# Separate completion semaphores for the low-order halves of the feed-forward hidden activation in a raw five-engine WKV plus FFN kernel

A Trainium2 kernel in raw Bass, reviewed for correctness before it was run.

## The reference

~~~python
import numpy as np
import jax
import jax.numpy as jnp
def _softmax(x, axis=-1):
    return jax.nn.softmax(x, axis=axis)
def _gelu(x):
    return jax.nn.gelu(x, approximate=True)
def _silu(x):
    return jax.nn.silu(x)
def _sigmoid(x):
    return jax.nn.sigmoid(x)
def _layernorm(x, axis=-1, eps=1e-05):
    m = jnp.mean(x, axis=axis, keepdims=True)
    v = jnp.var(x, axis=axis, keepdims=True)
    return (x - m) / jnp.sqrt(v + eps)
def _scatter_add(tgt, idx, src, axis=0):
    return tgt.at[idx].add(src)
def _segment_sum(src, seg, n):
    return jax.ops.segment_sum(src, seg, n)
kernel_name = 'mk_xattn_ffn_d1_seqx_r8_bc0f2d'
def setup_inputs(seed: int=0):
    np.random.seed(seed)
    _w = jnp.asarray
    def _rec_inputs():
        import jax
        import jax.numpy as jnp
        _rk = jax.random.key(seed)
        x = 0.000341 + 1 * jax.random.normal(jax.random.fold_in(_rk, 1), (16, 128, 256), jnp.float32)
        _lenS = 128 - jax.random.randint(jax.random.fold_in(_rk, 7), (16,), 0, max(1, 128 // 4) + 1, jnp.int32)
        _lenS2 = 128 - jax.random.randint(jax.random.fold_in(_rk, 8), (16,), 0, max(1, 128 // 4) + 1, jnp.int32)
        _ctx_2048P = jax.random.normal(jax.random.fold_in(_rk, 11), (16, 16, 256), jnp.float32)
        _ctx_2048c = jax.random.dirichlet(jax.random.fold_in(_rk, 511), 0.3 * jnp.ones((16,), jnp.float32), (16, 128))
        _ctx_2048t = jnp.einsum('bsk,bkd->bsd', _ctx_2048c, _ctx_2048P)
        _ctx_2048t = _ctx_2048t * jax.lax.rsqrt(jnp.mean(jnp.square(_ctx_2048t)) + 1e-12) * 0.953939
        ctx_2048 = -1.47943e-05 + 1.00017 * (_ctx_2048t + 0.3 * jax.random.normal(jax.random.fold_in(_rk, 611), (16, 128, 256), jnp.float32))
        return (x, ctx_2048)
    x, ctx_2048 = _rec_inputs()
    def _L0_xattn_setup():
        import jax, jax.numpy as jnp
        import numpy as np
        def _wkv(time_decay, time_first, k, v):
            w = -jnp.exp(time_decay)
            u = time_first
            B, T, C = k.shape
            aa = jnp.zeros((B, C), dtype=k.dtype)
            bb = jnp.zeros((B, C), dtype=k.dtype)
            pp = jnp.full((B, C), -1e+38, dtype=k.dtype)
            def step(carry, kv_t):
                aa, bb, pp = carry
                kt, vt = kv_t
                ww = u + kt
                q = jnp.maximum(pp, ww)
                e1 = jnp.exp(pp - q)
                e2 = jnp.exp(ww - q)
                y_t = (e1 * aa + e2 * vt) / (e1 * bb + e2)
                ww2 = pp + w
                q2 = jnp.maximum(ww2, kt)
                e1b = jnp.exp(ww2 - q2)
                e2b = jnp.exp(kt - q2)
                new_carry = (e1b * aa + e2b * vt, e1b * bb + e2b, q2)
                return (new_carry, y_t)
            ks = jnp.transpose(k, (1, 0, 2))
            vs = jnp.transpose(v, (1, 0, 2))
            _, ys = jax.lax.scan(step, (aa, bb, pp), (ks, vs))
            return jnp.transpose(ys, (1, 0, 2))
        key = jax.random.key(seed)
        k1, k2, k3, k4 = jax.random.split(key, 4)
        B, T, C = (8, 128, 256)
        return {'batch_size': B, 'seq_len': T, 'embedding_dim': C, 'time_decay': jax.random.normal(k1, (C,), dtype=jnp.float32), 'time_first': jax.random.normal(k2, (C,), dtype=jnp.float32), 'k': jax.random.normal(k3, (B, T, C), dtype=jnp.float32), 'v': jax.random.normal(k4, (B, T, C), dtype=jnp.float32)}
    _L0_xattn_all = _L0_xattn_setup()
    _L0_xattn_in = {k: v for k, v in _L0_xattn_all.items() if k in ('time_decay', 'time_first')}
    del _L0_xattn_all
    def _L0_ffn_setup():
        import jax, jax.numpy as jnp
        import numpy as np
        HIDDEN = 256
        INTER = 704
        B, S = (2, 256)
        def _ternary(key, shape):
            return jax.random.randint(key, shape, -1, 2).astype(jnp.float32)
        key = jax.random.key(seed)
        ks = jax.random.split(key, 7)
        x = jax.random.normal(ks[0], (B, S, HIDDEN), dtype=jnp.float32)
        gate_w = _ternary(ks[1], (INTER, HIDDEN))
        up_w = _ternary(ks[2], (INTER, HIDDEN))
        down_w = _ternary(ks[3], (HIDDEN, INTER))
        gate_s = jax.random.uniform(ks[4], (INTER,), minval=0.01, maxval=0.1, dtype=jnp.float32)
        up_s = jax.random.uniform(ks[5], (INTER,), minval=0.01, maxval=0.1, dtype=jnp.float32)
        down_s = jax.random.uniform(ks[6], (HIDDEN,), minval=0.01, maxval=0.1, dtype=jnp.float32)
        return {'x': x, 'gate_w': gate_w, 'up_w': up_w, 'down_w': down_w, 'gate_s': gate_s, 'up_s': up_s, 'down_s': down_s}
    _L0_ffn_all = _L0_ffn_setup()
    _L0_ffn_in = {k: v for k, v in _L0_ffn_all.items() if k in ('gate_w', 'up_w', 'down_w', 'gate_s', 'up_s', 'down_s')}
    del _L0_ffn_all
    return {'x': x, 'ctx_2048': ctx_2048, 'L0_xattn_time_decay': _L0_xattn_in['time_decay'], 'L0_xattn_time_first': _L0_xattn_in['time_first'], 'L0_ffn_gate_w': _L0_ffn_in['gate_w'], 'L0_ffn_up_w': _L0_ffn_in['up_w'], 'L0_ffn_down_w': _L0_ffn_in['down_w'], 'L0_ffn_gate_s': _L0_ffn_in['gate_s'], 'L0_ffn_up_s': _L0_ffn_in['up_s'], 'L0_ffn_down_s': _L0_ffn_in['down_s']}
def reference(x, ctx_2048, L0_xattn_time_decay, L0_xattn_time_first, L0_ffn_gate_w, L0_ffn_up_w, L0_ffn_down_w, L0_ffn_gate_s, L0_ffn_up_s, L0_ffn_down_s):
    import jax
    import jax.numpy as jnp
    def _L0_xattn_ref(batch_size, seq_len, embedding_dim, time_decay, time_first, k, v):
        import jax, jax.numpy as jnp
        import numpy as np
        def _wkv(time_decay, time_first, k, v):
            w = -jnp.exp(time_decay)
            u = time_first
            B, T, C = k.shape
            aa = jnp.zeros((B, C), dtype=k.dtype)
            bb = jnp.zeros((B, C), dtype=k.dtype)
            pp = jnp.full((B, C), -1e+38, dtype=k.dtype)
            def step(carry, kv_t):
                aa, bb, pp = carry
                kt, vt = kv_t
                ww = u + kt
                q = jnp.maximum(pp, ww)
                e1 = jnp.exp(pp - q)
                e2 = jnp.exp(ww - q)
                y_t = (e1 * aa + e2 * vt) / (e1 * bb + e2)
                ww2 = pp + w
                q2 = jnp.maximum(ww2, kt)
                e1b = jnp.exp(ww2 - q2)
                e2b = jnp.exp(kt - q2)
                new_carry = (e1b * aa + e2b * vt, e1b * bb + e2b, q2)
                return (new_carry, y_t)
            ks = jnp.transpose(k, (1, 0, 2))
            vs = jnp.transpose(v, (1, 0, 2))
            _, ys = jax.lax.scan(step, (aa, bb, pp), (ks, vs))
            return jnp.transpose(ys, (1, 0, 2))
        assert seq_len <= 128
        return _wkv(time_decay, time_first, k, v)
    def _L0_ffn_ref(x, gate_w, up_w, down_w, gate_s, up_s, down_s):
        import jax, jax.numpy as jnp
        import numpy as np
        HIDDEN = 256
        INTER = 704
        B, S = (2, 256)
        def _ternary(key, shape):
            return jax.random.randint(key, shape, -1, 2).astype(jnp.float32)
        b, s, h = x.shape
        xf = x.reshape(b * s, h)
        g = jnp.einsum('th,ih->ti', xf, gate_w) * gate_s
        u = jnp.einsum('th,ih->ti', xf, up_w) * up_s
        hdn = jax.nn.silu(g) * u
        out = jnp.einsum('ti,hi->th', hdn, down_w) * down_s
        return out.reshape(b, s, -1)
    x = x + _L0_xattn_ref(16, 128, 256, L0_xattn_time_decay, L0_xattn_time_first, _layernorm(x, axis=-1), ctx_2048)
    x = x + _L0_ffn_ref(_layernorm(x, axis=-1), L0_ffn_gate_w, L0_ffn_up_w, L0_ffn_down_w, L0_ffn_gate_s, L0_ffn_up_s, L0_ffn_down_s)
    return x
_drawn_inputs = setup_inputs
def setup_inputs(seed=0):
    import zlib
    import numpy as np
    out = dict(_drawn_inputs(seed))
    spreads = {}
    factors = {}
    for name, (base, spread) in spreads.items():
        noise = np.random.default_rng([zlib.crc32(name.encode()), seed]).standard_normal(out[name].shape)
        drawn = base * np.exp(spread * noise) if base else spread * noise
        out[name] = jnp.asarray(drawn.astype(out[name].dtype))
    for name, factor in factors.items():
        out[name] = (out[name] * factor).astype(out[name].dtype)
    return out
~~~

## The kernel before

This version failed with a semaphore race:

~~~text
SemaphoreRace: PE (I-1301) waits for semaphore $163 s_hl >= 11, which can be met by Pool (I-219) (incremented it to 11) and also by DVE (I-936) (incremented it to 12): on hardware the wait may pass after either.
~~~

~~~python
from contextlib import ExitStack
import concourse.bass as bass
from concourse import mybir
ALU = mybir.AluOpType
ACT = mybir.ActivationFunctionType
F32 = mybir.dt.float32
F32R = mybir.dt.float32r
I32 = mybir.dt.int32
AX_X = mybir.AxisListType.X
P = 128
B, T, C = 16, 128, 256
INTER = 704
CC = C // P
UB = 2
UT = UB * T
UNITS = B // UB
GU = 2
GT = GU * UT
GROUPS = UNITS // GU
SEG = CC * UB
PITCH = T + 1
FULL = INTER // P
REST = INTER - FULL * P
MC = FULL + 1
GUC = 2 * FULL + 1
EPS = 1e-5
F_MAX = 70.0
V_TD, V_TF, V_GS, V_US, V_DS = 0, CC, 2 * CC, 2 * CC + MC, 2 * CC + 2 * MC
V_N = V_DS + CC
assert 2 * REST == P and GT == 512
def build(nc, x_tok, x_ch, v_ch, w_gu, w_d, vecs, out_ch):
    with ExitStack() as ctx:
        def sb(name, shape, dt=F32):
            return ctx.enter_context(nc.sbuf_tensor(name, shape, dt))
        def psum(name, shape):
            return ctx.enter_context(nc.psum_tensor(name, shape, F32))
        def sem(name):
            return ctx.enter_context(nc.semaphore(name))
        xt = sb("xt", [P, B, C])
        xc = sb("xc", [P, CC, B * T])
        vc = sb("vc", [P, CC, B * T])
        wgu = sb("wgu", [P, CC * GUC * P])
        wgu_hi = sb("wgu_hi", [P, CC, GUC, P], F32R)
        wgu_lo = sb("wgu_lo", [P, CC, GUC, P], F32R)
        wd = sb("wd", [P, MC * C])
        wd_hi = sb("wd_hi", [P, MC, C], F32R)
        wd_lo = sb("wd_lo", [P, MC, C], F32R)
        vec = sb("vec", [P, V_N])
        ident = sb("ident", [P, P])
        ones = sb("ones", [P, 1])
        mhalf = sb("mhalf", [P, UB])
        decay = sb("decay", [P, SEG, PITCH])
        edc = sb("edc", [P, CC])
        dcol = sb("dcol", [P, CC])
        tfc = sb("tfc", [P, CC])
        nsc = sb("nsc", [P, CC])
        fcol = sb("fcol", [P, CC])
        wbits = sb("wbits", [P, 2], I32)
        wlow = sb("wlow", [P, 2], I32)
        wany = sb("wany", [P, 2])
        flag = sb("flag", [1, 2], I32)
        st1 = sb("st1", [P, UB, 6])
        mv1 = sb("mv1", [P, 2, UB, 2])
        ve1 = sb("ve1", [P, 2, UB])
        rs1 = sb("rs1", [P, 2, UB])
        kn = sb("kn", [P, 2, UB, C])
        ek = sb("ek", [P, 2, SEG, PITCH])
        pk = sb("pk", [P, 2, SEG, PITCH])
        sa = sb("sa", [P, SEG, PITCH])
        sbb = sb("sbb", [P, SEG, PITCH])
        num = sb("num", [P, 2, SEG, T])
        den = sb("den", [P, 2, SEG, T])
        lden = sb("lden", [P, SEG, T])
        rden = sb("rden", [P, 2, SEG, T])
        yk = sb("yk", [P, SEG, T])
        st2 = sb("st2", [P, UB, 6])
        mv2 = sb("mv2", [P, UB, 2])
        ve2 = sb("ve2", [P, UB])
        rs2 = sb("rs2", [P, UB])
        nb2 = sb("nb2", [P, UB])
        nt = sb("nt", [P, UB, C])
        xh = sb("xh", [P, 2, CC, GT], F32R)
        xl = sb("xl", [P, 2, CC, GT], F32R)
        sil = sb("sil", [P, 2, GT])
        h = sb("h", [P, 2, GT])
        hh = sb("hh", [P, FULL, GT], F32R)
        hl = sb("hl", [P, FULL, GT], F32R)
        hx = sb("hx", [P, GT], F32R)
        ps_k = psum("ps_k", [P, CC, UB, T])
        ps_x = psum("ps_x", [P, 512])
        ps_f = psum("ps_f", [P, 2, 2, GT])
        ps_d = psum("ps_d", [P, CC, GT])
        s_vec = sem("s_vec")
        s_xt = [sem(f"s_xt{g}") for g in range(GROUPS)]
        s_xc = [sem(f"s_xc{g}") for g in range(GROUPS)]
        s_vc = [sem(f"s_vc{g}") for g in range(GROUPS)]
        s_wgu, s_wd = sem("s_wgu"), sem("s_wd")
        s_out = sem("s_out")
        s_const = sem("s_const")
        s_ident = sem("s_ident")
        s_ones = sem("s_ones")
        s_zero = sem("s_zero")
        s_edc, s_dcol, s_tfc, s_f = sem("s_edc"), sem("s_dcol"), sem("s_tfc"), sem("s_f")
        s_decay = sem("s_decay")
        s_whi = sem("s_whi")
        s_wbits, s_wlow, s_wany, s_wcnt, s_flag = (sem(n) for n in ("s_wbits", "s_wlow", "s_wany", "s_wcnt", "s_flag"))
        s_wlo = sem("s_wlo")
        s_st1, s_mv1, s_ve1, s_rs1, s_kn = (sem(n) for n in ("s_st1", "s_mv1", "s_ve1", "s_rs1", "s_kn"))
        s_kT, s_ek, s_pk, s_pad = (sem(n) for n in ("s_kT", "s_ek", "s_pk", "s_pad"))
        s_sb, s_sa, s_den, s_num, s_ln, s_rd, s_yk, s_x1 = (sem(n) for n in (
            "s_sb", "s_sa", "s_den", "s_num", "s_ln", "s_rd", "s_yk", "s_x1"))
        s_x1T, s_st2, s_mv2, s_ve2, s_rs2, s_nb2, s_nt, s_nT, s_xh, s_xl = (sem(n) for n in (
            "s_x1T", "s_st2", "s_mv2", "s_ve2", "s_rs2", "s_nb2", "s_nt", "s_nT", "s_xh", "s_xl"))
        s_gu, s_sil, s_h, s_hh, s_hl, s_dn = (sem(n) for n in ("s_gu", "s_sil", "s_h", "s_hh", "s_hl", "s_dn"))
        s_fin = sem("s_fin")
        def unit_cols(u):
            return slice(u * UT, (u + 1) * UT)
        def unit_view(t, u):
            return t[:, :, unit_cols(u)].rearrange("p c (b t) -> p c b t", t=T)
        def seqs(t):
            return t.rearrange("p (c b) t -> p c b t", c=CC)
        block = ctx.enter_context(nc.Block())
        @block.sync
        def _(sp):
            def load_group(g):
                bs = slice(g * GU * UB, (g + 1) * GU * UB)
                ts = slice(g * GT, (g + 1) * GT)
                sp.dma_start(xt[:, bs, :], x_tok[bs, :, :].rearrange("b t c -> t b c")).then_inc(s_xt[g], 16)
                sp.dma_start(vc[:, :, ts], v_ch[:, ts].rearrange("(k p) n -> p k n", p=P)).then_inc(s_vc[g], 16)
                sp.dma_start(xc[:, :, ts], x_ch[:, ts].rearrange("(k p) n -> p k n", p=P)).then_inc(s_xc[g], 16)
            sp.dma_start(vec[:, :], vecs).then_inc(s_vec, 16)
            load_group(0)
            sp.dma_start(wgu[:, :], w_gu).then_inc(s_wgu, 16)
            sp.dma_start(wd[:, :], w_d).then_inc(s_wd, 16)
            for g in range(1, GROUPS):
                load_group(g)
            for g in range(GROUPS):
                for c in range(CC):
                    sp.wait_ge(s_fin, CC * g + c + 1)
                    sp.dma_start(out_ch[c * P:(c + 1) * P, g * GT:(g + 1) * GT],
                                 xc[:, c, g * GT:(g + 1) * GT]).then_inc(s_out, 16)
            sp.wait_ge(s_out, 16 * GROUPS * CC)
        @block.gpsimd
        def _(pool):
            nc.gpsimd.memset(mhalf[:, :], -0.5).then_inc(s_const, 1)
            nc.gpsimd.memset(ident[:, :], 0.0).then_inc(s_const, 1)
            pool.wait_ge(s_const, 2)
            nc.gpsimd.affine_select(out=ident[:, :], in_=ident[:, :], compare_op=ALU.not_equal, fill=1.0,
                                    base=0, pattern=[[-1, P]], channel_multiplier=1).then_inc(s_ident, 1)
            def rstd1(u):
                pool.wait_ge(s_ve1, u + 1)
                if u >= 2:
                    pool.wait_ge(s_kn, u - 1)
                nc.gpsimd.tensor_tensor(rs1[:, u % 2, :], ve1[:, u % 2, :], mhalf[:, :], ALU.pow).then_inc(s_rs1, 1)
            def weigh(u):
                pool.wait_ge(s_ek, u + 1)
                if u % GU == 0:
                    pool.wait_ge(s_vc[u // GU], 16)
                if u >= 2:
                    pool.wait_ge(s_num, u - 1)
                v = vc[:, :, unit_cols(u)].rearrange("p c (b t) -> p c b t", t=T)
                nc.gpsimd.tensor_tensor(seqs(pk[:, u % 2, :, 1:PITCH]), seqs(ek[:, u % 2, :, 1:PITCH]), v,
                                        ALU.mult).then_inc(s_pk, 1)
            def mix(u):
                pool.wait_ge(s_num, u + 1)
                pool.wait_ge(s_rd, u + 1)
                if u >= 1:
                    pool.wait_ge(s_x1, u)
                nc.gpsimd.tensor_tensor(yk[:, :, :], num[:, u % 2, :, :], rden[:, u % 2, :, :],
                                        ALU.mult).then_inc(s_yk, 1)
                if u % GU == 0:
                    pool.wait_ge(s_xc[u // GU], 16)
                pool.wait_ge(s_yk, u + 1)
                nc.gpsimd.tensor_tensor(unit_view(xc, u), unit_view(xc, u), seqs(yk[:, :, :]),
                                        ALU.add).then_inc(s_x1, 1)
            def rstd2(u):
                pool.wait_ge(s_ve2, u + 1)
                if u >= 1:
                    pool.wait_ge(s_nt, u)
                nc.gpsimd.tensor_tensor(rs2[:, :], ve2[:, :], mhalf[:, :], ALU.pow).then_inc(s_rs2, 1)
            def low(g, m):
                n = MC * g + m
                pool.wait_ge(s_hh, n + 1)
                if g >= 1:
                    pool.wait_ge(s_dn, n - MC + 1)
                nc.gpsimd.tensor_tensor(hl[:, m, :], h[:, m % 2, :], hh[:, m, :].bitcast(F32),
                                        ALU.subtract).then_inc(s_hl, 1)
            PLAN.gpsimd(rstd1=rstd1, weigh=weigh, mix=mix, rstd2=rstd2, low=low)
        @block.scalar
        def _(act):
            act.wait_ge(s_vec, 16)
            nc.scalar.activation(edc[:, :], vec[:, V_TD:V_TD + CC], ACT.Exp).then_inc(s_edc, 1)
            act.wait_ge(s_edc, 1)
            nc.scalar.activation(dcol[:, :], edc[:, :], ACT.Exp, scale=-1.0).then_inc(s_dcol, 1)
            act.wait_ge(s_tfc, 2)
            nc.scalar.activation(fcol[:, :], tfc[:, :], ACT.Exp).then_inc(s_f, 1)
            def expk(u):
                act.wait_ge(s_kT, u + 1)
                if u >= 2:
                    act.wait_ge(s_num, u - 1)
                for c in range(CC):
                    last = nc.scalar.activation(ek[:, u % 2, c * UB:(c + 1) * UB, 1:PITCH], ps_k[:, c, :, :],
                                                ACT.Exp, bias=nsc[:, c:c + 1])
                last.then_inc(s_ek, 1)
            def recip(u):
                act.wait_ge(s_den, u + 1)
                if u >= 1:
                    act.wait_ge(s_rd, u)
                nc.scalar.activation(lden[:, :, :], den[:, u % 2, :, :], ACT.Ln).then_inc(s_ln, 1)
                act.wait_ge(s_ln, u + 1)
                if u >= 2:
                    act.wait_ge(s_yk, u - 1)
                nc.scalar.activation(rden[:, u % 2, :, :], lden[:, :, :], ACT.Exp, scale=-1.0).then_inc(s_rd, 1)
            def norm2(u):
                act.wait_ge(s_nb2, u + 1)
                if u >= 1:
                    act.wait_ge(s_nT, u)
                for b in range(UB):
                    last = nc.scalar.activation(nt[:, b, :], ps_x[:, b * C:(b + 1) * C], ACT.Identity,
                                                scale=rs2[:, b:b + 1], bias=nb2[:, b:b + 1])
                last.then_inc(s_nt, 1)
            def high_n(u):
                g = u // GU
                act.wait_ge(s_nT, u + 1)
                if g >= 2:
                    act.wait_ge(s_gu, MC * (g - 1))
                o = (u % GU) * UT
                nc.scalar.activation(xh[:, g % 2, :, o:o + UT], ps_x[:, :].rearrange("p (c n) -> p c n", c=CC),
                                     ACT.Copy).then_inc(s_xh, 1)
            def silu(g, m):
                n = MC * g + m
                act.wait_ge(s_gu, n + 1)
                if n >= 2:
                    act.wait_ge(s_h, n - 1)
                if m < FULL:
                    nc.scalar.activation(sil[:, m % 2, :], ps_f[:, m % 2, 0, :], ACT.Silu,
                                         scale=vec[:, V_GS + m:V_GS + m + 1]).then_inc(s_sil, 1)
                else:
                    nc.scalar.activation(sil[REST:P, m % 2, :], ps_f[0:REST, m % 2, 0, :], ACT.Silu,
                                         scale=vec[0:REST, V_GS + m:V_GS + m + 1]).then_inc(s_sil, 1)
            def high_h(g, m):
                n = MC * g + m
                act.wait_ge(s_h, n + 1)
                if g >= 1:
                    act.wait_ge(s_dn, n - MC + 1)
                if m < FULL:
                    nc.scalar.activation(hh[:, m, :], h[:, m % 2, :], ACT.Copy).then_inc(s_hh, 1)
                else:
                    nc.scalar.activation(hx[REST:P, :], h[REST:P, m % 2, :], ACT.Copy).then_inc(s_hh, 1)
            PLAN.scalar(expk=expk, recip=recip, norm2=norm2, high_n=high_n, silu=silu, high_h=high_h)
        @block.vector
        def _(dve):
            nc.vector.memset(decay[:, :, :], 0.0).then_inc(s_zero, 1)
            nc.vector.memset(ones[:, :], 1.0).then_inc(s_ones, 1)
            dve.wait_ge(s_vec, 16)
            nc.vector.tensor_scalar(tfc[:, :], vec[:, V_TF:V_TF + CC], F_MAX, None, ALU.min).then_inc(s_tfc, 1)
            dve.wait_ge(s_tfc, 1)
            nc.vector.tensor_scalar(nsc[:, :], tfc[:, :], 0.0, -1.0, ALU.max, ALU.mult).then_inc(s_tfc, 1)
            def decay_tile():
                dve.wait_ge(s_zero, 1)
                dve.wait_ge(s_dcol, 1)
                for c in range(CC):
                    cols = decay[:, c * UB:(c + 1) * UB, 2:PITCH]
                    last = nc.vector.tensor_scalar(cols, cols, dcol[:, c:c + 1], None, ALU.add)
                last.then_inc(s_decay, 1)
            def weights_high(k):
                dve.wait_ge((s_wgu, s_wd)[k], 16)
                dst = (wgu_hi[:, :, :, :].rearrange("p c m n -> p (c m n)"), wd_hi[:, :, :].rearrange("p m n -> p (m n)"))[k]
                nc.vector.tensor_copy(dst, (wgu, wd)[k][:, :]).then_inc(s_whi, 1)
            def weights_check():
                for k, w in enumerate((wgu, wd)):
                    dve.wait_ge((s_wgu, s_wd)[k], 16)
                    nc.vector.tensor_reduce(wbits[:, k:k + 1], w[:, :].bitcast(I32), AX_X,
                                            ALU.bitwise_or).then_inc(s_wbits, 1)
                dve.wait_ge(s_wbits, 2)
                nc.vector.tensor_scalar(wlow[:, :], wbits[:, :], 0xFFF, None, ALU.bitwise_and).then_inc(s_wlow, 1)
                dve.wait_ge(s_wlow, 1)
                nc.vector.tensor_scalar(wany[:, :], wlow[:, :], 0.0, None, ALU.is_gt).then_inc(s_wany, 1)
            def stats1(u):
                if u % GU == 0:
                    dve.wait_ge(s_xt[u // GU], 16)
                if u >= 1:
                    dve.wait_ge(s_mv1, u)
                for b in range(UB):
                    last = nc.vector.bn_stats(st1[:, b, :], xt[:, u * UB + b, :])
                last.then_inc(s_st1, 1)
                dve.wait_ge(s_st1, u + 1)
                for b in range(UB):
                    last = nc.vector.bn_aggr(mv1[:, u % 2, b, :], st1[:, b, :])
                last.then_inc(s_mv1, 1)
                dve.wait_ge(s_mv1, u + 1)
                if u >= 2:
                    dve.wait_ge(s_rs1, u - 1)
                nc.vector.tensor_scalar(ve1[:, u % 2, :], mv1[:, u % 2, :, 1], EPS, None, ALU.add).then_inc(s_ve1, 1)
            def norm1(u):
                dve.wait_ge(s_rs1, u + 1)
                if u >= 2:
                    dve.wait_ge(s_kT, u - 1)
                for b in range(UB):
                    last = nc.vector.tensor_scalar(kn[:, u % 2, b, :], xt[:, u * UB + b, :], mv1[:, u % 2, b, 0:1],
                                                   rs1[:, u % 2, b:b + 1], ALU.subtract, ALU.mult)
                last.then_inc(s_kn, 1)
            def scan(u):
                s = u % 2
                dve.wait_ge(s_ek, u + 1)
                nc.vector.tensor_copy(ek[:, s, :, 0:1], ek[:, s, :, 1:2]).then_inc(s_pad, 1)
                dve.wait_ge(s_pk, u + 1)
                nc.vector.tensor_copy(pk[:, s, :, 0:1], pk[:, s, :, 1:2]).then_inc(s_pad, 1)
                if u == 0:
                    dve.wait_ge(s_decay, 1)
                else:
                    dve.wait_ge(s_num, u)
                dve.wait_ge(s_pad, 2 * u + 2)
                flat = [t.rearrange("p q t -> p (q t)") for t in (sbb[:, :, :], sa[:, :, :], decay[:, :, :],
                                                                  ek[:, s, :, :], pk[:, s, :, :])]
                nc.vector.tensor_tensor_scan(flat[0], flat[2], flat[3], 0.0, ALU.mult, ALU.add).then_inc(s_sb, 1)
                nc.vector.tensor_tensor_scan(flat[1], flat[2], flat[4], 0.0, ALU.mult, ALU.add).then_inc(s_sa, 1)
            def ratio(u):
                s = u % 2
                if u == 0:
                    dve.wait_ge(s_f, 1)
                if u >= 2:
                    dve.wait_ge(s_ln, u - 1)
                dve.wait_ge(s_sb, u + 1)
                for c in range(CC):
                    q = slice(c * UB, (c + 1) * UB)
                    last = nc.vector.scalar_tensor_tensor(den[:, s, q, :], ek[:, s, q, 1:PITCH], fcol[:, c:c + 1],
                                                          sbb[:, q, 0:T], ALU.mult, ALU.add)
                last.then_inc(s_den, 1)
                if u >= 2:
                    dve.wait_ge(s_yk, u - 1)
                dve.wait_ge(s_sa, u + 1)
                dve.wait_ge(s_den, u + 1)
                for c in range(CC):
                    q = slice(c * UB, (c + 1) * UB)
                    last = nc.vector.scalar_tensor_tensor(num[:, s, q, :], pk[:, s, q, 1:PITCH], fcol[:, c:c + 1],
                                                          sa[:, q, 0:T], ALU.mult, ALU.add)
                last.then_inc(s_num, 1)
            def stats2(u):
                dve.wait_ge(s_x1T, u + 1)
                if u >= 1:
                    dve.wait_ge(s_mv2, u)
                for b in range(UB):
                    last = nc.vector.bn_stats(st2[:, b, :], ps_x[:, b * C:(b + 1) * C])
                last.then_inc(s_st2, 1)
                dve.wait_ge(s_st2, u + 1)
                if u >= 1:
                    dve.wait_ge(s_nb2, u)
                for b in range(UB):
                    last = nc.vector.bn_aggr(mv2[:, b, :], st2[:, b, :])
                last.then_inc(s_mv2, 1)
                dve.wait_ge(s_mv2, u + 1)
                if u >= 1:
                    dve.wait_ge(s_rs2, u)
                nc.vector.tensor_scalar(ve2[:, :], mv2[:, :, 1], EPS, None, ALU.add).then_inc(s_ve2, 1)
            def bias2(u):
                dve.wait_ge(s_rs2, u + 1)
                if u >= 1:
                    dve.wait_ge(s_nt, u)
                nc.vector.scalar_tensor_tensor(nb2[:, :], mv2[:, :, 0], -1.0, rs2[:, :], ALU.mult,
                                               ALU.mult).then_inc(s_nb2, 1)
            def low_n(u):
                g = u // GU
                dve.wait_ge(s_xh, u + 1)
                if g >= 2:
                    dve.wait_ge(s_gu, MC * (g - 1))
                o = (u % GU) * UT
                nc.vector.tensor_tensor(xl[:, g % 2, :, o:o + UT], ps_x[:, :].rearrange("p (c n) -> p c n", c=CC),
                                        xh[:, g % 2, :, o:o + UT].bitcast(F32), ALU.subtract).then_inc(s_xl, 1)
            def gated(g, m):
                n = MC * g + m
                dve.wait_ge(s_sil, n + 1)
                if n >= 2:
                    dve.wait_ge(s_hh, n - 1)
                    if (n - 2) % MC < FULL:
                        dve.wait_ge(s_hl, (n - 2) // MC * MC + (n - 2) % MC + 1)
                r = slice(0, P) if m < FULL else slice(REST, P)
                part = 1 if m < FULL else 0
                nc.vector.scalar_tensor_tensor(h[r, m % 2, :], ps_f[r, m % 2, part, :], vec[r, V_US + m:V_US + m + 1],
                                               sil[r, m % 2, :], ALU.mult, ALU.mult).then_inc(s_h, 1)
            def low_rest(g):
                n = MC * g + FULL
                dve.wait_ge(s_hh, n + 1)
                if g >= 1:
                    dve.wait_ge(s_dn, n - MC + 1)
                nc.vector.tensor_tensor(hx[0:REST, :], h[REST:P, FULL % 2, :], hx[REST:P, :].bitcast(F32),
                                        ALU.subtract).then_inc(s_hl, 1)
            def finish(g):
                dve.wait_ge(s_dn, MC * (g + 1))
                dve.wait_ge(s_x1, GU * (g + 1))
                ts = slice(g * GT, (g + 1) * GT)
                for c in range(CC):
                    nc.vector.scalar_tensor_tensor(xc[:, c, ts], ps_d[:, c, :], vec[:, V_DS + c:V_DS + c + 1],
                                                   xc[:, c, ts], ALU.mult, ALU.add).then_inc(s_fin, 1)
            PLAN.vector(decay_tile=decay_tile, weights_high=weights_high, weights_check=weights_check, stats1=stats1,
                        norm1=norm1, scan=scan, ratio=ratio, stats2=stats2, bias2=bias2, low_n=low_n, gated=gated,
                        low_rest=low_rest, finish=finish)
        @block.tensor
        def _(pe):
            def k_T(u):
                pe.wait_ge(s_kn, u + 1)
                if u == 0:
                    pe.wait_ge(s_ident, 1)
                else:
                    pe.wait_ge(s_ek, u)
                for b in range(UB):
                    for c in range(CC):
                        last = nc.tensor.transpose(ps_k[:, c, b, :], kn[:, u % 2, b, c * P:(c + 1) * P], ident[:, :])
                last.then_inc(s_kT, 1)
            def x1_T(u):
                pe.wait_ge(s_x1, u + 1)
                if u >= 1:
                    pe.wait_ge(s_xl, u)
                for b in range(UB):
                    for c in range(CC):
                        t0 = u * UT + b * T
                        last = nc.tensor.transpose(ps_x[:, b * C + c * P:b * C + (c + 1) * P], xc[:, c, t0:t0 + T],
                                                   ident[:, :])
                last.then_inc(s_x1T, 1)
            def n_T(u):
                pe.wait_ge(s_nt, u + 1)
                for b in range(UB):
                    for c in range(CC):
                        last = nc.tensor.transpose(ps_x[:, c * UT + b * T:c * UT + (b + 1) * T],
                                                   nt[:, b, c * P:(c + 1) * P], ident[:, :])
                last.then_inc(s_nT, 1)
            def gate_up(g, m, weights):
                n = MC * g + m
                if m == 0:
                    pe.wait_ge(s_xl, GU * (g + 1))
                if n >= 2:
                    pe.wait_ge(s_h, n - 1)
                for part, tile in (((0, m), (1, FULL + m)) if m < FULL else ((0, 2 * FULL),)):
                    todo = [(w, c, x) for w in weights for c in range(CC) for x in (xh, xl)]
                    for i, (w, c, x) in enumerate(todo):
                        last = nc.tensor.matmul(ps_f[:, m % 2, part, :], w[0][:, c, tile, :], x[:, g % 2, c, :],
                                                start=i == 0, stop=i == len(todo) - 1)
                last.then_inc(s_gu, 1)
            def down(g, m, weights):
                n = MC * g + m
                if m == 0 and g >= 1:
                    pe.wait_ge(s_fin, CC * g)
                pe.wait_ge(s_hl, n + 1)
                for c in range(CC):
                    todo = [(w, a) for w in weights for a in ((hh[:, m, :], hl[:, m, :]) if m < FULL else (hx[:, :],))]
                    for i, (w, a) in enumerate(todo):
                        last = nc.tensor.matmul(ps_d[:, c, :], w[1][:, m, c * P:(c + 1) * P], a,
                                                start=m == 0 and i == 0, stop=m == MC - 1 and i == len(todo) - 1)
                last.then_inc(s_dn, 1)
            PLAN.tensor(pe, nc, s_whi, k_T=k_T, x1_T=x1_T, n_T=n_T, gate_up=gate_up, down=down,
                        high=[(wgu_hi, wd_hi)], both=[(wgu_hi, wd_hi), (wgu_lo, wd_lo)])
class PLAN:
    @staticmethod
    def units(g):
        return [GU * g + i for i in range(GU)] if 0 <= g < GROUPS else [None] * GU
    @staticmethod
    def gpsimd(rstd1, weigh, mix, rstd2, low):
        def on(f, *a):
            if a[0] is not None:
                f(*a)
        rstd1(0)
        rstd1(1)
        for g in range(-2, GROUPS):
            r0, r1 = PLAN.units(g + 2)
            l0, l1 = PLAN.units(g + 1)
            n0, n1 = PLAN.units(g + 3)
            ff = g if g >= 0 else None
            on(mix, l0)
            on(weigh, r0)
            on(mix, l1)
            on(weigh, r1)
            if ff is not None:
                low(g, 0)
            on(rstd2, l0)
            if ff is not None:
                low(g, 1)
                low(g, 2)
            on(rstd2, l1)
            if ff is not None:
                low(g, 3)
            on(rstd1, n0)
            if ff is not None:
                low(g, 4)
            on(rstd1, n1)
    @staticmethod
    def scalar(expk, recip, norm2, high_n, silu, high_h):
        def on(f, *a):
            if a[0] is not None:
                f(*a)
        for g in range(-2, GROUPS):
            r0, r1 = PLAN.units(g + 2)
            l0, l1 = PLAN.units(g + 1)
            on(expk, r0)
            on(recip, l0)
            on(expk, r1)
            on(recip, l1)
            ff = g >= 0
            if ff:
                silu(g, 0)
                silu(g, 1)
                high_h(g, 0)
            on(norm2, l0)
            if ff:
                silu(g, 2)
                high_h(g, 1)
            on(high_n, l0)
            if ff:
                silu(g, 3)
                high_h(g, 2)
            on(norm2, l1)
            if ff:
                silu(g, 4)
                high_h(g, 3)
            on(high_n, l1)
            if ff:
                silu(g, 5)
                high_h(g, 4)
                high_h(g, 5)
    @staticmethod
    def vector(decay_tile, weights_high, weights_check, stats1, norm1, scan, ratio, stats2, bias2, low_n, gated,
               low_rest, finish):
        def on(f, *a):
            if a[0] is not None:
                f(*a)
        stats1(0)
        stats1(1)
        norm1(0)
        norm1(1)
        decay_tile()
        for g in range(-2, GROUPS):
            r0, r1 = PLAN.units(g + 2)
            l0, l1 = PLAN.units(g + 1)
            n0, n1 = PLAN.units(g + 3)
            ff = g >= 0
            if ff:
                gated(g, 0)
            on(scan, r0)
            if ff:
                gated(g, 1)
            on(ratio, r0)
            on(stats2, l0)
            on(scan, r1)
            on(bias2, l0)
            if ff:
                gated(g, 2)
            on(ratio, r1)
            on(low_n, l0)
            if ff:
                gated(g, 3)
            on(stats2, l1)
            on(stats1, n0)
            on(bias2, l1)
            on(stats1, n1)
            if ff:
                gated(g, 4)
            if g == -2:
                weights_high(0)
                weights_high(1)
            on(norm1, n0)
            on(low_n, l1)
            on(norm1, n1)
            if ff:
                gated(g, 5)
                low_rest(g)
                finish(g)
    @staticmethod
    def tensor(pe, nc, s_whi, k_T, x1_T, n_T, gate_up, down, high, both):
        def on(f, *a):
            if a[0] is not None:
                f(*a)
        k_T(0)
        for g in range(-2, GROUPS):
            r0, r1 = PLAN.units(g + 2)
            l0, l1 = PLAN.units(g + 1)
            n0, n1 = PLAN.units(g + 3)
            ff = g >= 0
            on(k_T, r1)
            if g == 0:
                pe.wait_ge(s_whi, 2)
            if ff:
                gate_up(g, 0, high)
                gate_up(g, 1, high)
            on(x1_T, l0)
            if ff:
                gate_up(g, 2, high)
                down(g, 0, high)
            on(n_T, l0)
            if ff:
                gate_up(g, 3, high)
                down(g, 1, high)
            on(x1_T, l1)
            if ff:
                gate_up(g, 4, high)
                down(g, 2, high)
            on(n_T, l1)
            if ff:
                gate_up(g, 5, high)
                down(g, 3, high)
                down(g, 4, high)
            on(k_T, n0)
            if ff:
                down(g, 5, high)
def kernel(x, ctx_2048, L0_xattn_time_decay, L0_xattn_time_first, L0_ffn_gate_w, L0_ffn_up_w, L0_ffn_down_w,
           L0_ffn_gate_s, L0_ffn_up_s, L0_ffn_down_s):
    import numpy as np
    import concourse.bacc as bacc
    from concourse.bass_utils import run_bass_kernel_spmd
    x, v = np.asarray(x), np.asarray(ctx_2048)
    cut = FULL * P
    def tiles(w, n):
        return w.reshape(n, P, -1).transpose(1, 0, 2)
    gT, uT = np.asarray(L0_ffn_gate_w).T, np.asarray(L0_ffn_up_w).T
    gu = np.concatenate([gT[:, :cut], uT[:, :cut], gT[:, cut:], uT[:, cut:]], axis=1)
    dT = np.asarray(L0_ffn_down_w).T
    dT = np.concatenate([dT[:cut], dT[cut:], dT[cut:]], axis=0)
    gs, us = np.asarray(L0_ffn_gate_s), np.asarray(L0_ffn_up_s)
    cols = [np.asarray(L0_xattn_time_decay), np.asarray(L0_xattn_time_first), np.concatenate([gs, gs[cut:]]),
            np.concatenate([us, us[cut:]]), np.asarray(L0_ffn_down_s)]
    arrays = {
        "x_tok": x,
        "x_ch": x.reshape(B * T, C).T,
        "v_ch": v.reshape(B * T, C).T,
        "w_gu": tiles(gu, CC).reshape(P, CC * GUC * P),
        "w_d": tiles(dT, MC).reshape(P, MC * C),
        "vecs": np.concatenate([a.reshape(-1, P) for a in cols], axis=0).T,
    }
    arrays = {k: np.ascontiguousarray(a) for k, a in arrays.items()}
    nc = bacc.Bacc("TRN2", target_bir_lowering=False, num_devices=1)
    args = [nc.dram_tensor(k, a.shape, F32, kind="ExternalInput").ap() for k, a in arrays.items()]
    out = nc.dram_tensor("out_ch", (C, B * T), F32, kind="ExternalOutput").ap()
    build(nc, *args, out)
    r = run_bass_kernel_spmd(nc, [arrays], core_ids=[0])
    return np.ascontiguousarray(r.results[0]["out_ch"].T).reshape(B, T, C)
~~~

## The change

The kernel computes a WKV token mix and a gated FFN, each with its layer norm. It is pipelined over four groups of two units, with hand-placed semaphores on every engine. The hidden activation is split into a high and a low float32r part. Pool makes the low part of the five full tiles, and Vector makes the low part of the 64-row remainder. The edit gives Vector's remainder its own semaphore `s_hx`, so that `s_hl` counts only Pool's five tiles per group, and renumbers the waits in `gated` and `down` to match.

~~~diff
--- before.py
+++ after.py
@@ -111,8 +111,9 @@
             "s_sb", "s_sa", "s_den", "s_num", "s_ln", "s_rd", "s_yk", "s_x1"))
         s_x1T, s_st2, s_mv2, s_ve2, s_rs2, s_nb2, s_nt, s_nT, s_xh, s_xl = (sem(n) for n in (
             "s_x1T", "s_st2", "s_mv2", "s_ve2", "s_rs2", "s_nb2", "s_nt", "s_nT", "s_xh", "s_xl"))
         s_gu, s_sil, s_h, s_hh, s_hl, s_dn = (sem(n) for n in ("s_gu", "s_sil", "s_h", "s_hh", "s_hl", "s_dn"))
+        s_hx = sem("s_hx")
         s_fin = sem("s_fin")
         def unit_cols(u):
             return slice(u * UT, (u + 1) * UT)
         def unit_view(t, u):
@@ -372,9 +373,9 @@
                 dve.wait_ge(s_sil, n + 1)
                 if n >= 2:
                     dve.wait_ge(s_hh, n - 1)
                     if (n - 2) % MC < FULL:
-                        dve.wait_ge(s_hl, (n - 2) // MC * MC + (n - 2) % MC + 1)
+                        dve.wait_ge(s_hl, (n - 2) // MC * FULL + (n - 2) % MC + 1)
                 r = slice(0, P) if m < FULL else slice(REST, P)
                 part = 1 if m < FULL else 0
                 nc.vector.scalar_tensor_tensor(h[r, m % 2, :], ps_f[r, m % 2, part, :], vec[r, V_US + m:V_US + m + 1],
                                                sil[r, m % 2, :], ALU.mult, ALU.mult).then_inc(s_h, 1)
@@ -383,9 +384,9 @@
                 dve.wait_ge(s_hh, n + 1)
                 if g >= 1:
                     dve.wait_ge(s_dn, n - MC + 1)
                 nc.vector.tensor_tensor(hx[0:REST, :], h[REST:P, FULL % 2, :], hx[REST:P, :].bitcast(F32),
-                                        ALU.subtract).then_inc(s_hl, 1)
+                                        ALU.subtract).then_inc(s_hx, 1)
             def finish(g):
                 dve.wait_ge(s_dn, MC * (g + 1))
                 dve.wait_ge(s_x1, GU * (g + 1))
                 ts = slice(g * GT, (g + 1) * GT)
@@ -439,9 +440,12 @@
             def down(g, m, weights):
                 n = MC * g + m
                 if m == 0 and g >= 1:
                     pe.wait_ge(s_fin, CC * g)
-                pe.wait_ge(s_hl, n + 1)
+                if m < FULL:
+                    pe.wait_ge(s_hl, FULL * g + m + 1)
+                else:
+                    pe.wait_ge(s_hx, g + 1)
                 for c in range(CC):
                     todo = [(w, a) for w in weights for a in ((hh[:, m, :], hl[:, m, :]) if m < FULL else (hx[:, :],))]
                     for i, (w, a) in enumerate(todo):
                         last = nc.tensor.matmul(ps_d[:, c, :], w[1][:, m, c * P:(c + 1) * P], a,
~~~

## The check

The check is the build for the chip, then a run in the instruction-level simulator with its race detector on. The run must end, and the outputs must be finite and agree with the reference within bounds. The ways it can end:

A. it passes
B. a data race: two accesses to the same memory (SBUF, PSUM or DRAM) that nothing orders, a PSUM bank conflict among them
C. a semaphore race: a wait that different increments can meet, or an increment or clear that is not ordered with a wait and can change what the wait sees
D. deadlock or hang: instructions wait on each other for ever, whether the build finds the cycle, the simulator stops, or the run times out
E. NaN or inf turns up in an output or on the way
F. wrong values: finite, but they differ from the reference by more than the check allows
G. a read of memory that was never written or still holds another tile's data, or an access out of bounds
H. the build refuses the kernel: no space, an operand or instruction that the hardware rules do not allow, or a check of the builder such as low-precision accumulation
I. the chip stops the program with an error

## The review, before the run

**Constants.** `FULL` = 5, `REST` = 64, `MC` = 6, `GROUPS` = 4, eight units.

**The old race.** In group 0, Vector's `norm1(n1)` waits for Pool's `rstd1(n1)`, which Pool issues after `low(0,4)`. That happened to order `low_rest(0)` behind the Pool increment. From group 1 on no `n` units remain, so the order vanished. This explains the report at `>= 11`. Groups 2 and 3 drop further units, so they must be checked for other accidental ordering.

**`s_hl` counts.** Pool runs `low(g,0..4)` in order with one increment each.
- After `low(g,m)` the value is 5g+m+1.
- `down` waits `FULL * g + m + 1`, which is the same number.
- `gated` waits `(n - 2) // MC * FULL + (n - 2) % MC + 1`. For g=1, m=0 this is n-2=4, value 5, so `low(0,4)`. For g=3, m=5 it is n-2=21, value 19, so `low(3,3)`. Both are right.

**`s_hx` counts.** There is one increment per `low_rest(g)`, and PE waits `g + 1`. Only Vector increments it.

**Other semaphores.** Every other compute semaphore has one incrementing engine. Each load has its own DMA semaphore. `s_out` is waited on only at its full 128.

**Buffers, checked without help from the absent units:**
- `h`: `gated(n)` waits on `s_hh` and `s_hl` for n-2. The case with no `s_hl` wait is m=1, whose predecessor in the slot is tile 5. Its last reader is `low_rest(g-1)` on Vector itself. `finish(g-1)` lies between and waits `s_dn >= MC*g`; PE reached that only after `s_hx >= g`. Safe.
- `hh`, `hl`: writers wait `s_dn >= n - MC + 1`. PE's `down` waited for `low`, which had waited on `s_hh`. Safe.
- `hx`: ACT writes rows 64–127 and Vector writes rows 0–63 after `s_hh`, so `s_hx` covers both halves. Reuse waits on `s_dn`. Safe.
- `sil`, `ps_f`: reuse waits `s_h >= n - 1`, and `gated` itself waited on `s_sil`. Safe.
- `xh`, `xl`: from g=2 the writers wait `s_gu >= MC*(g-1)`, all of group g-2. Safe.
- `ps_x`: transposes, `stats2`, `norm2`, `high_n` and `low_n` form a chain, closed by `s_xl >= u`. No two engines are in the bank at once.
- `ps_d`: `down(g,0)` waits `s_fin >= CC*g`. Two banks, with `start` only on the first matmul in each.
- PSUM totals 1+1+4+2 = 8 banks.

**Deadlock.** Group 2 without `scan`, `ratio` and `k_T`: `down(2,0)` needs `low(2,0)`, then `high_h(2,0)`, then `gated(2,0)`, all upstream. `n_T(6)` needs `bias2(6)`, then `rstd2(6)`, which Pool issues right after `low(2,0)`. `down(2,4)` needs `high_h(2,4)`, behind `silu(2,5)`; PE issues `gate_up(2,5)` earlier. Group 3 is the same chain with fewer members. No cycle.

**Layout.** In tile 5, gate is on rows 0–63 and up on 64–127. `dT[cut:]` is duplicated, so the two halves of `hx` sum correctly. Both SBUF inputs of `low_rest` start at partition 64.

**Uninitialised reads.** `ek` and `pk` column 0 are written by the pad copies, and `decay` is fully memset. The `_lo` weights are never read, because the plan uses `high`. Ternary weights need no low part.

**Numerics.** Zero decay at columns 0 and 1 restarts each sequence. The pad makes the first token's ratio equal to v. `ek` and the sums share the factor exp(-max(tf,0)). The Ln/Exp reciprocal and the high/low split give small errors.

**Least trusted place.** The final values: the reported run stopped in group 1, so it gives no evidence of a completed output comparison. Second is `h` reuse across a group boundary, which rests on a transitive path through `finish`.

Chances: A 87, B 3, C 2, D 2, E 1, F 3, G 0.5, H 1, I 0.5.

Forecast: A

## The result

The version passed the check.

## Why

**The earlier report fixes the cause.** In the version before, Pool's `low` and Vector's `low_rest` both incremented `s_hl`, six per group. PE's wait for 11 is `n + 1` with n = 10, so it is `down(1,4)`. Pool's `low(1,4)` made 11 and Vector's `low_rest(1)` made 12.

`low_rest(1)` waits only on `s_hh` and `s_dn`. The Vector step before it, `gated(1,5)`, waits for Pool only as far as `low(1,3)`. Nothing put `low(1,4)` first.

In group 0 the order existed by accident. Vector's `norm1(7)` waits for `rstd1(7)`, which Pool issues after `low(0,4)`. Groups 1 to 3 have no such unit.

**One engine per counter.** Now `low_rest` ends in `.then_inc(s_hx, 1)`, so Pool alone moves `s_hl` and Vector alone moves `s_hx`. A wait for 5g+m+1 can be met first only by `low(g,m)`.

**The numbers.** The two old waits became three, each with the new count:
- `pe.wait_ge(s_hl, FULL * g + m + 1)` names `low(g,m)`.
- `pe.wait_ge(s_hx, g + 1)` names `low_rest(g)`.
- `dve.wait_ge(s_hl, (n - 2) // MC * FULL + (n - 2) % MC + 1)` names the low part of tile n-2.

One slip would have been to leave `MC` in the last line. `gated(2,0)` has n = 12, so it would wait for 2·6-6+4+1 = 11. Two groups give 10, and the eleventh increment is `low(2,0)`. That needs `high_h(2,0)`, which needs `s_h` from `gated(2,0)` itself: a deadlock (not run).

Leaving `n + 1` in the `m < FULL` wait of `down` would make `down(1,4)` wait for the same `low(2,0)`. That stands behind `finish(1)`, which waits for `down(1,5)` (not run). A wait one too low in `down` would let PE read a tile of `hl` before Pool wrote it (not run).

**`hx` has two writers and one wait.** ACT writes rows 64–127 and Vector rows 0–63, yet PE waits only on `s_hx`. That is enough because `low_rest` begins with `dve.wait_ge(s_hh, n + 1)`. Before the next overwrite, both writers wait `s_dn >= n - MC + 1`, which for tile 5 is 6g, the end of `down(g-1,5)`. Without the `s_hh` wait, ACT's half would be unordered both with Vector's read and with PE (not run).

**`h` across groups.** `gated(g,1)` reuses the slot of tile 5 of the previous group and has no `s_hl` wait there. ACT's reader is covered by `s_hh >= 6g`. Vector's reader is covered through `finish(g-1)`, whose `dve.wait_ge(s_dn, MC * (g + 1))` passes only after PE saw `s_hx`. This path survives the split because `down(g,5)` still waits for `low_rest(g)`.

**No stronger wait than was meant before.** Each new wait names the same producer instruction that the old count was meant to name. `down(g,5)` no longer counts `low(g,4)` itself, but PE has already waited for it in `down(g,4)`.

**What the evidence leaves open.** The passing run shows that the race is gone, that the run ends, and that the values are within bounds. It gives no error margin, and it does not isolate any one of the waits above. The earlier report stopped the check, so it said nothing about values.

## On a chip

The page "ScalarE: Activation LUTs" of the Trainium skill measures `Exp` as off by up to 165 ULP on the chip for inputs in [1,2) and describes activation functions as table fits. This kernel takes its reciprocal through `ACT.Ln` and `ACT.Exp` and also uses `ACT.Silu`. Nothing shown compares the simulator's results for those, for the `ALU.pow` on Pool or for the `F32R` rounding with the chip's, so numerical agreement there stays open.

## The review in hindsight

The forecast was right. The deciding step was the count "After `low(g,m)` the value is 5g+m+1", set against every wait on `s_hl`, together with "Only Vector increments it" for `s_hx`. Those two statements close both the old fault and the likeliest slip in renumbering.

The review also explained why the report came at 11 and not in group 0, by finding the accidental order through `norm1` and `rstd1`. It then looked at the later groups for the same kind of dependence.

One real gap is that the deadlock walk covers groups 2 and 3 only. Groups 0 and 1, which still run `scan` and `ratio`, are not walked. A line saying that each new wait names the producer the old one was meant to name would have shown for all groups that the edit adds no new dependence, though not that the earlier version was free of deadlock.

Its least trusted place, the final values, was a fair choice, since the earlier report could not speak for them.

## What to carry to other kernels

A counting semaphore whose waits name one particular increment needs a single incrementing compute engine, or an explicit order among its incrementers; DMAs issued from one engine do not complete in issue order. When a counter is split, recompute every wait on it with the new number of increments per trip, and test the number on a later trip, where a wrong factor first shows. Check the last trips too: a wait that belongs to other work may supply the order in early trips and be absent at the end, as in the reported race.
